# A change to a kernel

A Trainium2 kernel in Tile for eight cores. Each change is traced through the code before it is run; then its result is given, and at the end why.

## The inputs

From the reference program:

~~~python
kernel_name = 'mk_macaron_d1_jaxref_r8_fdc018'
_drawn_inputs = setup_float32
def setup_float32(seed: int=0):
    np.random.seed(seed)
    _w = jnp.asarray
    def _L0_attn_setup():
        import jax, jax.numpy as jnp
        import numpy as np
        D_MODEL = 256
        N_HEADS = 16
        HEAD_DIM = D_MODEL // N_HEADS
        key = jax.random.key(0)
        ks = jax.random.split(key, 5)
        b, l, d = (2, 256, D_MODEL)
        x = jax.random.normal(ks[0], (b, l, d), dtype=jnp.float32)
        s_qkv = 1.0 / np.sqrt(d)
        W_qkv = jax.random.uniform(ks[1], (3 * d, d), dtype=jnp.float32, minval=-s_qkv, maxval=s_qkv)
        b_qkv = jax.random.uniform(ks[2], (3 * d,), dtype=jnp.float32, minval=-s_qkv, maxval=s_qkv)
        W_out = jax.random.uniform(ks[3], (d, d), dtype=jnp.float32, minval=-s_qkv, maxval=s_qkv)
        b_out = jax.random.uniform(ks[4], (d,), dtype=jnp.float32, minval=-s_qkv, maxval=s_qkv)
        return {'x': x, 'W_qkv': W_qkv, 'b_qkv': b_qkv, 'W_out': W_out, 'b_out': b_out}
    _L0_attn_in = _L0_attn_setup()
    def _L0_ffn_setup():
        import jax, jax.numpy as jnp
        import numpy as np
        HIDDEN = 256
        N_EXPERTS = 8
        N_SHARED = 2
        TOP_K = 2
        MOE_FF = 176
        SHARED_FF = N_SHARED * MOE_FF
        SCALE = 2.5
        BATCH, SEQ = (2, 128)
        key = jax.random.key(0)
        ks = jax.random.split(key, 8)
        s = 0.02
        return {'hidden_states': jax.random.normal(ks[0], (BATCH, SEQ, HIDDEN), jnp.float32), 'gate_w': jax.random.normal(ks[1], (N_EXPERTS, HIDDEN), jnp.float32) * s, 'shared_wg': jax.random.normal(ks[2], (SHARED_FF, HIDDEN), jnp.float32) * s, 'shared_wu': jax.random.normal(ks[3], (SHARED_FF, HIDDEN), jnp.float32) * s, 'shared_wd': jax.random.normal(ks[4], (HIDDEN, SHARED_FF), jnp.float32) * s, 'exp_wg': jax.random.normal(ks[5], (N_EXPERTS, MOE_FF, HIDDEN), jnp.float32) * s, 'exp_wu': jax.random.normal(ks[6], (N_EXPERTS, MOE_FF, HIDDEN), jnp.float32) * s, 'exp_wd': jax.random.normal(ks[7], (N_EXPERTS, HIDDEN, MOE_FF), jnp.float32) * s}
    _L0_ffn_in = _L0_ffn_setup()
    _d = {'L0_attn_x': _L0_attn_in['x'], 'L0_attn_W_qkv': _L0_attn_in['W_qkv'], 'L0_attn_b_qkv': _L0_attn_in['b_qkv'], 'L0_attn_W_out': _L0_attn_in['W_out'], 'L0_attn_b_out': _L0_attn_in['b_out'], 'L0_ffn_gate_w': _L0_ffn_in['gate_w'], 'L0_ffn_shared_wg': _L0_ffn_in['shared_wg'], 'L0_ffn_shared_wu': _L0_ffn_in['shared_wu'], 'L0_ffn_shared_wd': _L0_ffn_in['shared_wd'], 'L0_ffn_exp_wg': _L0_ffn_in['exp_wg'], 'L0_ffn_exp_wu': _L0_ffn_in['exp_wu'], 'L0_ffn_exp_wd': _L0_ffn_in['exp_wd']}
    _x0 = _d['L0_attn_x']
    _d['L0_attn_x'] = jax.random.normal(jax.random.fold_in(jax.random.key(0), 1), (4, 1024, 256), dtype=_x0.dtype)
    del _x0
    return _d
def setup_float32(seed=0):
    import zlib
    import numpy as np
    out = dict(_drawn_inputs(seed))
    spreads = {}
    factors = {'L0_ffn_shared_wg': 2.873,
     'L0_ffn_shared_wu': 2.839,
     'L0_ffn_shared_wd': 2.84,
     'L0_ffn_gate_w': 3.099,
     'L0_ffn_exp_wg': 2.689}
    for name, (base, spread) in spreads.items():
        noise = np.random.default_rng([zlib.crc32(name.encode()), seed]).standard_normal(out[name].shape)
        drawn = base * np.exp(spread * noise) if base else spread * noise
        out[name] = jnp.asarray(drawn.astype(out[name].dtype))
    for name, factor in factors.items():
        out[name] = (out[name] * factor).astype(out[name].dtype)
    return out
def setup_inputs():
    return {k: jnp.asarray(v).astype(jnp.bfloat16) for k, v in setup_float32(0).items()}
~~~

## The kernel

This version passes the check below.

~~~python
import contextlib
import numpy as np
import ml_dtypes
from concourse import bass, mybir
from concourse.libnrt import (
    TRN2_NUM_CORES_PER_NODE,
    PhysicalAddress,
    get_dma_mask_from_physical,
    logical_to_physical_core_id,
)
NODE = TRN2_NUM_CORES_PER_NODE
F32 = mybir.dt.float32
BF16 = mybir.dt.bfloat16
ACT = mybir.ActivationFunctionType
ALU = mybir.AluOpType
POOL = mybir.EngineType.Pool
D = 256
T = 512
TT = 4
NE = 8
EF = 176
SF = 352
FE = NE * EF
FF = FE + SF
NF = 14
NH = 16
HD = 16
VA = HD + 1
EPS = 1e-5
KW = 2 * 4 * 128
VW = 4 * NH * VA
def input_shard_spec():
    return {"L0_attn_x": (("core_a", "core_b"), None, None)}
def _phys(arm, r):
    return logical_to_physical_core_id(arm.logical - arm.logical % 8 + r, arm.node_id_4, trn_type="TRN2")
def _send(cc, arm, dst_rank, dst, src, sem):
    d = _phys(arm, dst_rank)
    pa = PhysicalAddress.from_phys(d)
    mask = get_dma_mask_from_physical(_phys(arm, arm.logical % 8), d)
    cc.remote_dma(dst, src, remote_sem=sem, pid=pa.pnc, routing_id=pa.rid, dma_engine_mask=mask)
    return bin(mask).count("1")
def _total_at_0(arm):
    return sum(bin(get_dma_mask_from_physical(_phys(arm, r), _phys(arm, 0))).count("1") for r in range(8))
def kernel(tc, ins, outs):
    nc = tc.nc
    x_d = ins["L0_attn_x"]
    out_d = outs[0]
    ar = np.arange(128)
    big = np.float32(3e38)
    k32 = ar[:, None] % 32
    q32 = np.arange(32)[None, :]
    m_le = np.where(k32 <= q32, big, 0.0)
    m_lt = np.where(k32 < q32, big, 0.0)
    sel_np = np.zeros((128, 128), np.float32)
    for e in range(NE):
        sel_np[e, e * 16:(e + 1) * 16] = 1.0
    ca_np = np.concatenate([np.eye(128), m_le, sel_np], axis=1).astype(ml_dtypes.bfloat16)
    mk_np = np.stack([m_lt, m_le]).astype(ml_dtypes.bfloat16)
    cf_np = np.zeros((128, 10), np.float32)
    for h in range(4):
        cf_np[(ar % 64) // 16 == h, h] = 1.0
        cf_np[ar // 32 == h, 4 + h] = 1.0
    cf_np[:64, 8] = 0.25
    cf_np[64:, 9] = 0.25
    kk = (np.arange(4)[:, None, None] * 32 + np.zeros((1, 4, 1)) + np.arange(32)[None, None, :]).reshape(1, 512)
    md_np = np.full((2, 7, 128, 512), -1e30, np.float32)
    md_np[:, 0:3] = big
    md_np[0, 3] = np.where(kk < ar[:, None], big, -1e30)
    md_np[1, 3] = np.where(kk <= ar[:, None], big, -1e30)
    md_d = nc.inline_tensor(np.ascontiguousarray(md_np.astype(ml_dtypes.bfloat16)), name="md_const")
    ca_d = nc.inline_tensor(np.ascontiguousarray(ca_np), name="ca_const")
    mk_d = nc.inline_tensor(np.ascontiguousarray(mk_np), name="mk_const")
    cf_d = nc.inline_tensor(cf_np, name="cf_const")
    with (
        tc.sbuf_pool(name="const", bufs=1) as cp,
        tc.sbuf_pool(name="work", bufs=2) as wp,
        tc.psum_pool(name="ps", bufs=2) as pp,
        tc.manual_schedule(engines={POOL, mybir.EngineType.SP}),
        tc.tile_pool(name="dram", bufs=1, space=bass.MemoryType.DRAM) as dp,
    ):
        gates = {}
        last_act = [None]
        safe_path = [False]
        def after_gate(name):
            if safe_path[0]:
                return contextlib.nullcontext()
            return tc.issue_after(gates[name].ins) if name in gates else contextlib.nullcontext()
        def switch_table(name, table):
            with tc.issue_after(last_act[0].ins):
                gates[name] = nc.scalar.preload_act_table_set(table)
        def act_exp(out, in_):
            with after_gate("exp"):
                last_act[0] = nc.scalar.activation(out=out, in_=in_, func=ACT.Exp)
        def ps_g():
            return pp.tile([128, 2, 256], F32, name="pg", tag="pg", bufs=2, offset=0)
        def ps_u():
            return pp.tile([128, 2, 256], F32, name="pu", tag="pu", bufs=3, offset=4096)
        def ps_po():
            return pp.tile([128, 2, D], F32, name="po", tag="po", bufs=1, offset=10240)
        def ps_s():
            return pp.tile([128, 1024], F32, name="sp", tag="sp", bufs=2, offset=0)
        def ps_o():
            return pp.tile([128, NH, VA], F32, name="og", tag="og", bufs=2, offset=8192)
        def ps_m(shape, dt=F32):
            return pp.tile(shape, dt, name="pm", tag="pm", bufs=2, offset=12288)
        pid = nc.sync.partition_id()
        par = pid % 2
        nc.scalar.preload_act_table_set("silu_and_others")
        x0 = cp.tile([128, TT, D], BF16, name="x0")
        xv = x_d[0].rearrange("(t p two) d -> two p t d", two=2, p=128)
        nc.sync.dma_start(out=x0[:], in_=xv[bass.ds(par, 1)].rearrange("o p t d -> (o p) t d"))
        ca = cp.tile([128, 288], BF16, name="ca")
        nc.scalar.dma_start(out=ca[:], in_=ca_d[:, :])
        ident = ca[:, 0:128]
        mown = ca[:, 128:160]
        sell = ca[:, 160:288]
        gw = cp.tile([16, D], BF16, name="gw")
        nc.vector.memset(gw[:], 0.0)
        nc.scalar.dma_start(out=gw[0:NE, :], in_=ins["L0_ffn_gate_w"][:, :])
        cf = cp.tile([128, 10], F32, name="cf")
        nc.scalar.dma_start(out=cf[:], in_=cf_d[:, :])
        mask4, maskv, halfm = cf[:, 0:4], cf[:, 4:8], cf[:, 8:10]
        bcol = cp.tile([128, 6], BF16, name="bcol")
        nc.scalar.dma_start(out=bcol[:], in_=ins["L0_attn_b_qkv"][:].rearrange("(j p) -> p j", p=128))
        bo = cp.tile([128, D], BF16, name="bo")
        nc.scalar.dma_start(out=bo[:], in_=ins["L0_attn_b_out"][:].partition_broadcast(128))
        wdn = cp.tile([128, 2, FE], BF16, name="wdn", tag="wdn")
        wdp = cp.tile([128, 2, NF * 128], BF16, name="wdp", tag="wdp")
        wgT = cp.tile([128, 2, NF * 128], BF16, name="wgT")
        wuT = cp.tile([128, 2, NF * 128], BF16, name="wuT")
        for w in (wdp, wgT, wuT):
            nc.vector.memset(w[:, :, FF:NF * 128], 0.0)
        gwT = cp.tile([128, 2, 16], BF16, name="gwT")
        nc.sync.dma_start_transpose(out=wgT[:, :, FE:FF], in_=ins["L0_ffn_shared_wg"][:, :])
        nc.sync.dma_start_transpose(out=gwT[:], in_=gw[:])
        nc.sync.dma_start_transpose(out=wuT[:, :, FE:FF], in_=ins["L0_ffn_shared_wu"][:, :])
        eg = ins["L0_ffn_exp_wg"].rearrange("e f d -> (e f) d")
        eu = ins["L0_ffn_exp_wu"].rearrange("e f d -> (e f) d")
        for a, b in ((0, 3 * EF), (3 * EF, FE)):
            nc.sync.dma_start_transpose(out=wgT[:, :, a:b], in_=eg[a:b, :])
            nc.sync.dma_start_transpose(out=wuT[:, :, a:b], in_=eu[a:b, :])
        for dt in range(2):
            nc.sync.dma_start(
                out=wdn[:, dt, :].rearrange("p (e f) -> p e f", e=NE),
                in_=ins["L0_ffn_exp_wd"][:, dt * 128:(dt + 1) * 128, :].rearrange("e p f -> p e f"),
            )
        nc.sync.dma_start(
            out=wdp[:, :, FE:FF], in_=ins["L0_ffn_shared_wd"].rearrange("(j p) f -> p j f", p=128)
        )
        wqT = cp.tile([128, 2, 768], BF16, name="wqT")
        nc.sync.dma_start_transpose(out=wqT[:], in_=ins["L0_attn_W_qkv"][:, :])
        wdT = cp.tile([128, NF, D], BF16, name="wdT")
        wgL = cp.tile([128, 2, 3, 128], BF16, name="wgL")
        wuL = cp.tile([128, 2, 3, 128], BF16, name="wuL")
        for dt in range(2):
            v = wdn[:, dt, :].rearrange("p (e f) -> p e f", e=NE)
            nc.vector.tensor_copy(
                out=wdp[:, dt, 0:1024].rearrange("p (e c) -> p e c", e=NE), in_=v[:, :, 0:128]
            )
            nc.vector.tensor_copy(
                out=wdp[:, dt, 1024:FE].rearrange("p (j e c) -> p e j c", j=3, e=NE),
                in_=v[:, :, 128:EF].rearrange("p e (j c) -> p e j c", j=3),
            )
        for dt in range(2):
            nc.sync.dma_start_transpose(out=wdT[:, :, dt * 128:(dt + 1) * 128], in_=wdp[:, dt, :])
        woT = cp.tile([128, 2, D], BF16, name="woT")
        nc.sync.dma_start_transpose(out=woT[:], in_=ins["L0_attn_W_out"][:, :])
        mpar = cp.tile([128, 32], BF16, name="mpar")
        nc.sync.dma_start(out=mpar[:], in_=mk_d[bass.ds(par, 1)].rearrange("o p t -> (o p) t"))
        mhalf = cp.tile([128, 2], F32, name="mhalf")
        nc.gpsimd.memset(mhalf[:], -0.5)
        euler = cp.tile([128, TT, 2], F32, name="euler")
        nc.gpsimd.memset(euler[:], float(np.e))
        m8r = cp.tile([128, TT, 8], F32, name="m8r")
        wpad = cp.tile([128, TT, 128], BF16, name="wpad")
        nc.gpsimd.memset(wpad[:], 0.0)
        nc.gpsimd.memset(m8r[:], 3.0e38)
        kv = [cp.tile([128, KW + VW], BF16, name=f"kv{t}") for t in range(TT)]
        kvp = [cp.tile([128, KW + VW], BF16, name=f"kvp{t}") for t in range(TT)]
        pd = [cp.tile([128, 4, 4, 128], BF16, name=f"pd{i}") for i in range(2)]
        def kbd(b):
            return b[:, 0:KW].rearrange("p (j k h c) -> p j k h c", j=2, k=4, h=4)
        def vbd(b):
            return b[:, KW:KW + VW].rearrange("p (k h e) -> p k h e", k=16, h=4)
        def ln_stats(xt, t):
            st = wp.tile([128, 6], F32, name="st")
            mv = wp.tile([128, 2], F32, name="mv", bufs=4)
            rs = wp.tile([128, 1], F32, name="rs", bufs=4)
            nc.vector.bn_stats(out=st[:], in_=xt[:, t, :])
            nc.vector.bn_aggr(out=mv[:], in_=st[:])
            nc.vector.tensor_scalar(out=rs[:], in0=mv[:, 1:2], scalar1=EPS, scalar2=None, op0=ALU.add)
            nc.gpsimd.tensor_tensor(out=rs[:], in0=rs[:], in1=mhalf[:, 0:1], op=ALU.pow)
            return mv, rs
        def layernorm_tile(xt, t, dst, stats, copy=None):
            mv, rs = stats
            xn = wp.tile([128, D], BF16, name="xn")
            nc.vector.tensor_scalar(
                out=xn[:], in0=xt[:, t, :], scalar1=mv[:, 0:1], scalar2=rs[:], op0=ALU.subtract, op1=ALU.mult
            )
            tp = ps_m([128, 2, 128], BF16)
            for k in range(2):
                nc.tensor.transpose(tp[:, k, :], xn[:, k * 128:(k + 1) * 128], ident)
            if copy == "act":
                nc.scalar.activation(out=dst, in_=tp[:], func=ACT.Copy)
            else:
                nc.vector.tensor_copy(out=dst, in_=tp[:])
        def router_a(xT, ts, lp=None):
            n = len(ts)
            lg = ps_m([128, n, 16])
            for i, t in enumerate(ts):
                for k in range(2):
                    nc.tensor.matmul(
                        lg[:, i, :], lhsT=xT[:, k, t * 128:(t + 1) * 128], rhs=gwT[:, k, :],
                        start=(k == 0), stop=(k == 1),
                    )
            lgs = wp.tile([128, n, NE], F32, name="lgs")
            m8 = wp.tile([128, n, 8], F32, name="m8")
            sg = wp.tile([128, n, 2], F32, name="sg")
            rep = wp.tile([128, n, NE], F32, name="rep")
            isel = wp.tile([128, n, NE], F32, name="isel")
            is1 = wp.tile([128, n, NE], F32, name="is1")
            nc.vector.tensor_copy(out=lgs[:], in_=lg[:, :, 0:NE])
            for i in range(n):
                nc.vector.max(out=m8[:, i, :], in_=lgs[:, i, :])
            ng = wp.tile([128, n, 2], F32, name="ng")
            nc.vector.tensor_scalar(out=ng[:], in0=m8[:, :, 0:2], scalar1=-1.0, scalar2=None, op0=ALU.mult)
            nc.gpsimd.tensor_tensor(out=sg[:], in0=euler[:, 0:n, :], in1=ng[:], op=ALU.pow)
            nc.vector.tensor_copy(out=m8r[:, ts[0]:ts[0] + n, 0:2], in_=m8[:, :, 0:2])
            for i, t in enumerate(ts):
                nc.vector.match_replace(
                    out=rep[:, i, :], in_to_replace=m8r[:, t, :], in_values=lgs[:, i, :], imm_value=-3.0e38
                )
            nc.vector.tensor_tensor(out=isel[:], in0=lgs[:], in1=rep[:], op=ALU.not_equal)
            nc.vector.tensor_tensor(
                out=is1[:], in0=lgs[:], in1=m8[:, :, 0:1].broadcast_to([128, n, NE]), op=ALU.is_equal
            )
            return sg, isel, is1
        def router_b(ts, r):
            n = len(ts)
            sg, isel, is1 = r
            nc.vector.tensor_scalar(out=sg[:], in0=sg[:], scalar1=1.0, scalar2=None, op0=ALU.add)
            nc.vector.reciprocal(out=sg[:], in_=sg[:])
            sm = wp.tile([128, n, 1], F32, name="sm")
            nc.vector.scalar_tensor_tensor(
                out=sm[:], in0=sg[:, :, 0:1], scalar=1e-20, in1=sg[:, :, 1:2], op0=ALU.add, op1=ALU.add
            )
            nc.vector.reciprocal(out=sm[:], in_=sm[:])
            w2 = wp.tile([128, n, 2], F32, name="w2")
            nc.vector.scalar_tensor_tensor(
                out=w2[:], in0=sg[:], scalar=2.5, in1=sm[:].broadcast_to([128, n, 2]), op0=ALU.mult, op1=ALU.mult
            )
            dw = wp.tile([128, n, 1], F32, name="dw")
            nc.vector.tensor_tensor(out=dw[:], in0=w2[:, :, 0:1], in1=w2[:, :, 1:2], op=ALU.subtract)
            wv = wp.tile([128, n, NE], F32, name="wv")
            nc.vector.tensor_tensor(out=wv[:], in0=is1[:], in1=dw[:].broadcast_to([128, n, NE]), op=ALU.mult)
            nc.vector.tensor_tensor(
                out=wv[:], in0=wv[:], in1=w2[:, :, 1:2].broadcast_to([128, n, NE]), op=ALU.add
            )
            nc.vector.tensor_tensor(out=wpad[:, ts[0]:ts[0] + n, 0:NE], in0=wv[:], in1=isel[:], op=ALU.mult)
        def weights_bcast(ts, wball=None):
            n = len(ts) * 128
            tw = ps_m([128, n], BF16)
            for i, t in enumerate(ts):
                nc.tensor.transpose(tw[:, i * 128:(i + 1) * 128], wpad[:, t, :], ident)
            wT = wp.tile([128, n], BF16, name="wT")
            nc.vector.tensor_copy(out=wT[:], in_=tw[:])
            scr = dp.tile([NE, n], BF16, name="scr", tag=f"scr{n}", bufs=2)
            nc.sync.dma_start(out=scr[:], in_=wT[0:NE, :])
            if wball is None:
                wball = cp.tile([128, 9, n], BF16, name=f"wball{n}", tag=f"wball{n}", bufs=2 if n > 128 else 1)
            nc.sync.dma_start(
                out=wball[:, 0:8, :], in_=scr[:].rearrange("e t -> (e t)").partition_broadcast(128)
            )
            wl = ps_m([128, n])
            nc.tensor.matmul(wl[:], lhsT=sell, rhs=wT[:], start=True, stop=True)
            nc.vector.tensor_copy(out=wball[:, 8, :], in_=wl[:])
            return wball
        def weights_pe(ts, wball=None):
            n = len(ts) * 128
            wr = wp.tile([128, len(ts), NE, 16], BF16, name="wr")
            nc.vector.tensor_copy(
                out=wr[:], in_=wpad[:, ts[0]:ts[0] + len(ts), 0:NE].unsqueeze(3).broadcast_to(
                    [128, len(ts), NE, 16]
                )
            )
            if wball is None:
                wball = cp.tile([128, 9, n], BF16, name=f"wball{n}", tag=f"wball{n}", bufs=2 if n > 128 else 1)
            for e0 in range(0, 9, 2):
                es = list(range(e0, min(e0 + 2, 9)))
                wps = ps_m([128, 2, n])
                for j, e in enumerate(es):
                    for i, t in enumerate(ts):
                        lhsT = wpad[:, t, e:e + 1].broadcast_to([128, 128]) if e < 8 else wr[:, i].rearrange(
                            "p e c -> p (e c)"
                        )
                        nc.tensor.matmul(
                            wps[:, j, i * 128:(i + 1) * 128], lhsT=lhsT, rhs=ident, start=True, stop=True
                        )
                nc.scalar.activation(out=wball[:, e0:e0 + len(es), :], in_=wps[:, 0:len(es), :], func=ACT.Copy)
            return wball
        PAIRS = [(11, 12), (13, 0), (1, 2), (3, 4), (5, 6), (7, 8), (9, 10)]
        NP = len(PAIRS)
        def lhs_up(w, wl, k, f):
            if f < 8:
                return w[:, k, f * EF:f * EF + 128]
            if f < 11:
                return wl[:, k, f - 8, :]
            return w[:, k, FE + (f - 11) * 128:FE + (f - 10) * 128]
        def up(xT, hf, p, h):
            g, u = ps_g(), ps_u()
            for ps, w, wl in ((g, wgT, wgL), (u, wuT, wuL)):
                for i, f in enumerate(PAIRS[p]):
                    for k in range(2):
                        nc.tensor.matmul(
                            ps[:, i, :], lhsT=lhs_up(w, wl, k, f), rhs=xT[:, k, hf * 256:(hf + 1) * 256],
                            start=(k == 0), stop=(k == 1), skip_group_check=True,
                        )
            s = wp.tile([128, 2, 256], BF16, name="s", bufs=3)
            with after_gate("silu"):
                silu = nc.scalar.activation(out=s[:], in_=g[:], func=ACT.Silu)
            if not safe_path[0]:
                last_act[0] = silu
            nc.vector.tensor_tensor(out=h[:, 2 * p:2 * p + 2, :], in0=u[:], in1=s[:], op=ALU.mult)
        def gate(h, p, wball):
            if p == 0:
                return
            if p == 1:
                ho, wo = h[:, 3, :], wball[:, 0, :]
            elif p == 6:
                ho, wo = h[:, 12:14, :], wball[:, 8:9, :].broadcast_to([128, 2, 256])
            else:
                ho, wo = h[:, 2 * p:2 * p + 2, :], wball[:, 2 * p - 3:2 * p - 1, :]
            nc.vector.tensor_tensor(out=ho, in0=ho, in1=wo, op=ALU.mult)
        def down(h, p, po):
            for t in range(2):
                for i, f in enumerate(PAIRS[p]):
                    nc.tensor.matmul(
                        po[:, t, :], lhsT=h[:, 2 * p + i, t * 128:(t + 1) * 128], rhs=wdT[:, f, :],
                        start=(p == 0 and i == 0 and t == 0), stop=(p == NP - 1 and i == 1),
                        skip_group_check=True,
                    )
        def new_h():
            return cp.tile([128, NF, 256], BF16, name="h", tag="h", bufs=2)
        xnT = cp.tile([128, 2, T], BF16, name="xnT")
        sts = [ln_stats(x0, t) for t in range(TT)]
        for t in range(TT):
            layernorm_tile(x0, t, xnT[:, :, t * 128:(t + 1) * 128], sts[t], copy="act")
        x1 = cp.tile([128, TT, D], F32, name="x1")
        x1b = cp.tile([128, TT, D], F32, name="x1b")
        x2 = cp.tile([128, TT, D], F32, name="x2")
        xaT = cp.tile([128, 2, T], BF16, name="xaT")
        xcT = cp.tile([128, 2, T], BF16, name="xcT")
        qpad = cp.tile([128, 2, 2, T], BF16, name="qpad")
        cvec = cp.tile([128, D], F32, name="cvec")
        bq = cp.tile([128, 6], F32, name="bq")
        bqh = cp.tile([128, 2, 2], F32, name="bqh")
        hA, hB = new_h(), new_h()
        ALLT = list(range(TT))
        rt = router_a(xnT, ALLT)
        up(xnT, 0, 0, hA)
        router_b(ALLT, rt)
        wb1all = cp.tile([128, 9, T], BF16, name="wb1all", tag="wball")
        wbA, wbB = wb1all[:, :, 0:256], wb1all[:, :, 256:512]
        weights_pe([0, 1], wbA)
        weights_bcast([2, 3], wbB)
        up(xnT, 0, 1, hA)
        for w, wl in ((wgT, wgL), (wuT, wuL)):
            for k in range(2):
                nc.vector.tensor_copy(
                    out=wl[:, k].rearrange("p j (e c) -> p e j c", e=NE),
                    in_=w[:, k, 0:FE].rearrange("p (e f) -> p e f", e=NE)[:, :, 128:EF].rearrange(
                        "p e (j c) -> p e j c", j=3
                    ),
                )
        up(xnT, 0, 2, hA)
        up(xnT, 0, 3, hA)
        for i in range(2):
            for j in range(1, 4):
                nc.gpsimd.memset(pd[i][:, j, :, 0:32 * j], 0.0)
        for t in range(TT):
            nc.vector.tensor_copy(
                out=vbd(kv[t])[:, :, :, HD:VA],
                in_=maskv.unsqueeze(1).unsqueeze(3).broadcast_to([128, 16, 4, 1]),
            )
        nc.vector.tensor_copy(out=bq[:], in_=bcol[:])
        for j in range(2):
            nc.vector.tensor_scalar(
                out=bqh[:, j, :], in0=halfm, scalar1=bq[:, j:j + 1], scalar2=None, op0=ALU.mult
            )
        cctx = tc.collective(
            replica_groups=[list(range(8))], shared_outs=[b[:] for b in kvp], sems=TT, alternate_barrier_sems=True
        )
        cc = cctx.__enter__()
        for p in range(4, NP):
            up(xnT, 0, p, hA)
        def prep_steps(t, po):
            ts = slice(t * 128, (t + 1) * 128)
            early = t < 2
            st = {}
            def s0():
                nc.vector.scalar_tensor_tensor(
                    out=x1[:, t, :], in0=po[:, t % 2, :], scalar=0.5, in1=x0[:, t, :], op0=ALU.mult, op1=ALU.add
                )
                st["s"] = ln_stats(x1, t)
            def s1():
                layernorm_tile(x1, t, xaT[:, :, ts], st["s"], copy="act" if early else None)
                st["xrep"] = xrep = wp.tile([128, 2, 4, 4, 32], BF16, name="xrep")
                for k in range(2):
                    nc.gpsimd.tensor_copy(
                        out=xrep[:, k],
                        in_=xaT[:, k, ts].rearrange("p (b c) -> p b c", b=4).unsqueeze(2).broadcast_to(
                            [128, 4, 4, 32]
                        ),
                    )
            def s2():
                qk = ps_m([128, 4, 128])
                for jj in (2, 3, 0, 1):
                    for k in range(2):
                        nc.tensor.matmul(
                            qk[:, jj, :], lhsT=wqT[:, k, jj * 128:(jj + 1) * 128], rhs=xaT[:, k, ts],
                            start=(k == 0), stop=(k == 1),
                        )
                ksb = wp.tile([128, 2, 128], BF16, name="ksb")
                for j in range(2):
                    nc.scalar.activation(
                        out=ksb[:, j, :], in_=qk[:, 2 + j, :], func=ACT.Identity, bias=bq[:, 2 + j:3 + j]
                    )
                for hh in range(4):
                    nc.vector.tensor_scalar(
                        out=kbd(kv[t])[:, :, :, hh, :], in0=ksb[:].rearrange("p j (k c) -> p j k c", k=4),
                        scalar1=mask4[:, hh:hh + 1], scalar2=None, op0=ALU.mult,
                    )
                for j in range(2):
                    for hf in range(2):
                        if early:
                            nc.scalar.activation(
                                out=qpad[:, j, hf, ts], in_=qk[:, j, :], func=ACT.Identity,
                                bias=bqh[:, j, hf:hf + 1], scale=halfm[:, hf:hf + 1],
                            )
                        else:
                            nc.vector.tensor_scalar(
                                out=qpad[:, j, hf, ts], in0=qk[:, j, :], scalar1=bq[:, j:j + 1],
                                scalar2=halfm[:, hf:hf + 1], op0=ALU.add, op1=ALU.mult,
                            )
            def sv(half):
                vps = ps_m([128, 2 * D])
                for i in range(2):
                    kb = 2 * half + i
                    for k in range(2):
                        nc.tensor.matmul(
                            vps[:, i * D:(i + 1) * D],
                            lhsT=st["xrep"][:, k, kb].rearrange("p h c -> p (h c)"),
                            rhs=wqT[:, k, 2 * D:3 * D], start=(k == 0), stop=(k == 1),
                        )
                vd = vbd(kv[t])[:, 8 * half:8 * half + 8, :, 0:HD]
                vs = vps[:].rearrange("p (k h e) -> p k h e", k=8, h=4)
                if early and half == 0:
                    for hh in range(4):
                        nc.scalar.activation(
                            out=vd[:, :, hh, :], in_=vs[:, :, hh, :], func=ACT.Copy, scale=maskv[:, hh:hh + 1]
                        )
                else:
                    nc.vector.tensor_tensor(
                        out=vd, in0=vs, in1=maskv.unsqueeze(1).unsqueeze(3).broadcast_to([128, 8, 4, HD]),
                        op=ALU.mult,
                    )
            def s3():
                sv(0)
            def s4():
                sv(1)
                n = 0
                for arm in tc.SwitchCoreId([POOL], n=4 * NODE):
                    n = _send(cc, arm, (arm.logical % 8) ^ 1, kvp[t][:], kv[t][:], cc.sems[t])
                cc.wait_inc(cc.sems[t], n, acquire=[kvp[t][:]])
            return [s0, s1, s2, s3, s4]
        def cvec_step():
            cvp = ps_m([128, D])
            for j in range(2):
                nc.tensor.matmul(
                    cvp[:], lhsT=bcol[:, 4 + j:5 + j].broadcast_to([128, 128]), rhs=woT[:, j, :],
                    start=(j == 0), stop=(j == 1),
                )
            nc.vector.tensor_tensor(out=cvec[:], in0=cvp[:], in1=bo[:], op=ALU.add)
        def x1b_step(t):
            nc.vector.tensor_tensor(out=x1b[:, t, :], in0=x1[:, t, :], in1=cvec[:], op=ALU.add)
        poA = ps_po()
        up(xnT, 1, 0, hB)
        for p in range(3):
            gate(hA, p, wbA)
        up(xnT, 1, 1, hB)
        down(hA, 0, poA)
        down(hA, 1, poA)
        gate(hA, 3, wbA)
        gate(hA, 4, wbA)
        up(xnT, 1, 2, hB)
        down(hA, 2, poA)
        down(hA, 3, poA)
        gate(hA, 5, wbA)
        gate(hA, 6, wbA)
        up(xnT, 1, 3, hB)
        down(hA, 4, poA)
        down(hA, 5, poA)
        down(hA, 6, poA)
        p0, p1 = prep_steps(0, poA), prep_steps(1, poA)
        p0[0]()
        p1[0]()
        poB = ps_po()
        gate(hB, 1, wbB)
        gate(hB, 2, wbB)
        up(xnT, 1, 4, hB)
        p0[1]()
        p1[1]()
        gate(hB, 3, wbB)
        up(xnT, 1, 5, hB)
        down(hB, 0, poB)
        p0[2]()
        gate(hB, 4, wbB)
        up(xnT, 1, 6, hB)
        switch_table("exp", "exp_and_others")
        p1[2]()
        gate(hB, 5, wbB)
        p0[3]()
        down(hB, 1, poB)
        p0[4]()
        gate(hB, 6, wbB)
        cvec_step()
        og = {}
        og_first = {}
        def smm(sp, c, w, src, g, kb, q0):
            nc.tensor.matmul(
                sp[:, c:c + w],
                lhsT=(kv if src == 0 else kvp)[kb // 4][:, 0:KW].rearrange("p (j k c) -> p j k c", j=2, k=4)[
                    :, g // 2, kb % 4, :
                ],
                rhs=qpad[:, g // 2, g % 2, q0:q0 + w], start=True, stop=True, skip_group_check=True,
            )
        def pv(lhsT, src, g, kb, qt):
            if qt not in og:
                og[qt] = ps_o()
                og_first[qt] = True
            nc.tensor.matmul(
                og[qt][:, g * 4:(g + 1) * 4, :], lhsT=lhsT,
                rhs=vbd((kv if src == 0 else kvp)[kb // 4])[:, (kb % 4) * 4 + g, :, :],
                start=og_first[qt], stop=False, skip_group_check=True,
            )
            og_first[qt] = False
        def units_of(src, qt, pdt):
            q0 = qt * 128
            msk = mown if src == 0 else mpar[:]
            fulls = [(g, kb) for kb in range(4 * qt) for g in range(4)]
            def mask(j):
                dv = pdt[:, j, :, j * 32:(j + 1) * 32]
                nc.vector.tensor_tensor(
                    out=dv, in0=dv, in1=msk.unsqueeze(1).broadcast_to([128, 4, 32]), op=ALU.min
                )
            def diag(js, rest):
                sp = {}
                widths = [128 - 32 * j for j in js]
                offs = [0, 512] if js[0] == 0 else [0, 256]
                def S():
                    sp[0] = t = ps_s()
                    for j, w, o in zip(js, widths, offs):
                        for g in range(4):
                            smm(t, o + g * w, w, src, g, 4 * qt + j, q0 + 32 * j)
                    for i, (g, kb) in enumerate(rest):
                        smm(t, 512 + i * 128, 128, src, g, kb, q0)
                def E():
                    t = sp[0]
                    for j, w, o in zip(js, widths, offs):
                        act_exp(pdt[:, j, :, 32 * j:128], t[:, o:o + 4 * w].rearrange("p (g c) -> p g c", g=4))
                        mask(j)
                    if rest:
                        sp[1] = pt = wp.tile([128, 1024], BF16, name="pt", bufs=4)
                        n = len(rest) * 128
                        act_exp(pt[:, 0:n], t[:, 512:512 + n])
                def V():
                    for i, (g, kb) in enumerate(rest):
                        pv(sp[1][:, i * 128:(i + 1) * 128], src, g, kb, qt)
                    for j in js:
                        for g in range(4):
                            pv(pdt[:, j, g, :], src, g, 4 * qt + j, qt)
                return S, E, V
            def full(blocks):
                sp = {}
                def S():
                    sp[0] = t = ps_s()
                    for i, (g, kb) in enumerate(blocks):
                        smm(t, i * 128, 128, src, g, kb, q0)
                def E():
                    sp[1] = pt = wp.tile([128, 1024], BF16, name="pt", bufs=4)
                    n = len(blocks) * 128
                    act_exp(pt[:, 0:n], sp[0][:, 0:n])
                def V():
                    for i, (g, kb) in enumerate(blocks):
                        pv(sp[1][:, i * 128:(i + 1) * 128], src, g, kb, qt)
                return S, E, V
            us = [diag((0, 1), []), diag((2, 3), fulls[:4])]
            todo = fulls[4:]
            while todo:
                us.append(full(todo[:8]))
                todo = todo[8:]
            return us
        mv3 = {}
        rls = cp.tile([128, TT, NH, 1], F32, name="rls")
        ones = cp.tile([128, 1], BF16, name="ones")
        nc.gpsimd.memset(ones[:], 1.0)
        nbad = cp.tile([1, 1], mybir.dt.int32, name="nbad")
        def count_bad():
            rlf = rls[:].rearrange("p t h o -> p (t h o)")
            rc = wp.tile([128, TT * NH], F32, name="rc")
            bad = wp.tile([128, TT * NH], BF16, name="bad")
            nc.vector.tensor_scalar(out=rc[:], in0=rlf, scalar1=1e-30, scalar2=1e18, op0=ALU.max, op1=ALU.min)
            nc.vector.tensor_tensor(out=bad[:], in0=rlf, in1=rc[:], op=ALU.not_equal)
            cnt = ps_m([1, TT * NH])
            nc.tensor.matmul(
                cnt[:], lhsT=ones[:], rhs=bad[:], start=True, stop=True
            )
            nc.vector.tensor_reduce(out=nbad[:], in_=cnt[:], axis=mybir.AxisListType.X, op=ALU.max)
        def true_max_path(po, wb):
            AX = mybir.AxisListType
            safe_path[0] = True
            kvd = dp.tile([2 * TT, 128, KW + VW], BF16, name="kvd")
            for n in range(2 * TT):
                nc.sync.dma_start(out=kvd[n], in_=(kv if n < TT else kvp)[n % TT][:])
            md = cp.tile([128, 2 * TT, 512], BF16, name="md", tag="wdp")
            mx = cp.tile([128, NH], F32, name="mx")
            oacc = cp.tile([128, NH, VA], F32, name="oacc")
            kst = cp.tile([128, KW + VW], BF16, name="kst", tag="wdn")
            zero = cp.tile([128, 256], BF16, name="zero")
            xq = cp.tile([128, 1, D], F32, name="xq")
            xqT = cp.tile([128, 2, 128], BF16, name="xqT")
            nc.vector.memset(zero[:], 0.0)
            def scores(g, n, qt):
                sp = ps_u()
                spf = sp[:].rearrange("p a b -> p (a b)")
                nc.tensor.matmul(
                    spf, lhsT=qpad[:].rearrange("p j f t -> p (j f t)")[:, bass.ds(g * 512 + qt * 128, 128)],
                    rhs=kst[:, bass.ds((g // 2) * 512, 512)], start=True, stop=True,
                )
                sc = wp.tile([128, 4, 4, 32], F32, name="sc", bufs=1)
                nc.vector.tensor_tensor(
                    out=sc[:].rearrange("p k h c -> p (k h c)"), in0=spf,
                    in1=md[:, bass.ds(n, 1), :].rearrange("p o c -> p (o c)"), op=ALU.min,
                )
                return sc
            with tc.For_i(0, TT, 1) as qt:
                nc.sync.dma_start(
                    out=md[:, 0:TT, :], in_=md_d[1, bass.ds(3 - qt, TT)].rearrange("t p c -> p t c")
                )
                nc.sync.dma_start(
                    out=md[:, TT:2 * TT, :],
                    in_=md_d[bass.ds(par, 1), bass.ds(3 - qt, TT)].rearrange("o t p c -> p (o t) c"),
                )
                nc.vector.memset(mx[:], -3e38)
                nc.vector.memset(oacc[:], 0.0)
                with tc.For_i(0, 2 * TT, 1) as n:
                    nc.sync.dma_start(out=kst[:], in_=kvd[bass.ds(n, 1)].rearrange("o p c -> (o p) c"))
                    mn = wp.tile([128, NH], F32, name="mn")
                    for g in range(4):
                        sc = scores(g, n, qt)
                        nc.vector.tensor_reduce(
                            out=mn[:, 4 * g:4 * g + 4].unsqueeze(2), in_=sc[:].rearrange("p k h c -> p h k c"),
                            axis=AX.XY, op=ALU.max,
                        )
                    nc.vector.tensor_tensor(out=mx[:], in0=mx[:], in1=mn[:], op=ALU.max)
                with tc.For_i(0, 2 * TT, 1) as n:
                    nc.sync.dma_start(out=kst[:], in_=kvd[bass.ds(n, 1)].rearrange("o p c -> (o p) c"))
                    with tc.For_i(0, 4, 1) as g:
                        sc = scores(g, n, qt)
                        pe = wp.tile([128, 4, 128], BF16, name="pe", bufs=1)
                        nc.vector.tensor_tensor(
                            out=sc[:], in0=sc[:],
                            in1=mx[:, bass.ds(g * 4, 4)].unsqueeze(1).unsqueeze(3).broadcast_to([128, 4, 4, 32]),
                            op=ALU.subtract,
                        )
                        nc.scalar.activation(
                            out=pe[:].rearrange("p k c -> p (k c)"), in_=sc[:].rearrange("p k h c -> p (k h c)"),
                            func=ACT.Exp,
                        )
                        tp = pp.tile([128, 4, 128], BF16, name="pg", tag="pg", bufs=2, offset=0)
                        for kb in range(4):
                            nc.tensor.transpose(tp[:, kb, :], pe[:, kb, :], ident)
                        pt = wp.tile([128, 1024], BF16, name="pt", bufs=4)
                        nc.vector.tensor_copy(out=pt[:, 0:512], in_=tp[:].rearrange("p k q -> p (k q)"))
                        o = ps_m([128, 4, VA])
                        vv = kst[:, KW:KW + VW].rearrange("p (k g) -> p k g", k=4)
                        for kb in range(4):
                            nc.tensor.matmul(
                                o[:].rearrange("p h e -> p (h e)"), lhsT=pt[:, kb * 128:(kb + 1) * 128], rhs=vv[:, kb, bass.ds(g * 4 * VA, 4 * VA)],
                                start=(kb == 0), stop=(kb == 3),
                            )
                        oa = oacc[:, bass.ds(g * 4, 4), :]
                        nc.vector.tensor_tensor(out=oa, in0=oa, in1=o[:], op=ALU.add)
                rl = wp.tile([128, NH, 1], F32, name="rl")
                nc.vector.reciprocal(out=rl[:], in_=oacc[:, :, HD:VA])
                on = wp.tile([128, NH, HD], BF16, name="on")
                nc.vector.tensor_tensor(
                    out=on[:], in0=oacc[:, :, 0:HD], in1=rl[:].broadcast_to([128, NH, HD]), op=ALU.mult
                )
                onf = on[:].rearrange("p h e -> p (h e)")
                tp = ps_m([128, 2, 128], BF16)
                for k in range(2):
                    nc.tensor.transpose(tp[:, k, :], onf[:, k * 128:(k + 1) * 128], ident)
                onT = wp.tile([128, 2, 128], BF16, name="onT")
                nc.vector.tensor_copy(out=onT[:], in_=tp[:])
                pa = ps_m([128, D])
                for k in range(2):
                    nc.tensor.matmul(pa[:], lhsT=onT[:, k, :], rhs=woT[:, k, :], start=(k == 0), stop=(k == 1))
                nc.vector.tensor_tensor(
                    out=xq[:, 0, :], in0=pa[:], in1=x1b[:, bass.ds(qt, 1), :].rearrange("p o d -> p (o d)"),
                    op=ALU.add,
                )
                nc.vector.tensor_copy(out=x2[:, bass.ds(qt, 1), :], in_=xq[:])
                layernorm_tile(xq, 0, xqT[:], ln_stats(xq, 0))
                nc.vector.tensor_copy(out=xcT[:, :, bass.ds(qt * 128, 128)], in_=xqT[:])
                router_b([0], router_a(xqT, [0]))
                wq = weights_bcast([0])
                nc.vector.tensor_copy(out=wb[:, :, bass.ds(qt * 128, 128)], in_=wq[:])
            for t in range(2):
                nc.tensor.matmul(
                    po[:, t, :], lhsT=zero[:, 0:128], rhs=zero[:], start=(t == 0), stop=False, skip_group_check=True
                )
            def ffn_tile(lg, lu, f, we):
                g, u = ps_g(), ps_u()
                for ps, lw in ((g, lg), (u, lu)):
                    for k in range(2):
                        nc.tensor.matmul(
                            ps[:, 0, :], lhsT=lw(k), rhs=xcT[:, k, 0:256], start=(k == 0), stop=(k == 1)
                        )
                sl = wp.tile([128, 256], BF16, name="sl")
                ht = wp.tile([128, 256], BF16, name="ht")
                nc.scalar.activation(out=sl[:], in_=g[:, 0, :], func=ACT.Silu)
                nc.vector.tensor_tensor(out=ht[:], in0=u[:, 0, :], in1=sl[:], op=ALU.mult)
                if we is not None:
                    nc.vector.tensor_tensor(
                        out=ht[:], in0=ht[:], in1=wb[:, we, 0:256].rearrange("p o c -> p (o c)"), op=ALU.mult
                    )
                for t in range(2):
                    nc.tensor.matmul(
                        po[:, t, :], lhsT=ht[:, t * 128:(t + 1) * 128],
                        rhs=wdT[:, bass.ds(f, 1), :].rearrange("p o d -> p (o d)"),
                        start=False, stop=False, skip_group_check=True,
                    )
            with tc.For_i(0, NE, 1) as f:
                ffn_tile(
                    lambda k: wgT[:, k, bass.ds(f * EF, 128)], lambda k: wuT[:, k, bass.ds(f * EF, 128)],
                    f, bass.ds(f, 1),
                )
            with tc.For_i(0, 3, 1) as f:
                ffn_tile(
                    lambda k: wgL[:, k, bass.ds(f, 1), :].rearrange("p o c -> p (o c)"),
                    lambda k: wuL[:, k, bass.ds(f, 1), :].rearrange("p o c -> p (o c)"),
                    f + 8, slice(8, 9),
                )
            with tc.For_i(0, 3, 1) as f:
                ffn_tile(
                    lambda k: wgT[:, k, bass.ds(f * 128 + FE, 128)], lambda k: wuT[:, k, bass.ds(f * 128 + FE, 128)],
                    f + 11, None,
                )
            safe_path[0] = False
        def finish_steps(qt):
            st = {}
            def f0():
                o = og[qt]
                rl = wp.tile([128, NH, 1], F32, name="rl") if safe_path[0] else rls[:, qt]
                nc.vector.reciprocal(out=rl[:], in_=o[:, :, HD:VA])
                st["on"] = on = wp.tile([128, NH, HD], BF16, name="on")
                nc.vector.tensor_tensor(
                    out=on[:], in0=o[:, :, 0:HD], in1=rl[:].broadcast_to([128, NH, HD]), op=ALU.mult
                )
            def f1():
                onf = st["on"][:].rearrange("p h e -> p (h e)")
                tp = ps_m([128, 2, 128], BF16)
                for k in range(2):
                    nc.tensor.transpose(tp[:, k, :], onf[:, k * 128:(k + 1) * 128], ident)
                st["onT"] = onT = wp.tile([128, 2, 128], BF16, name="onT")
                nc.vector.tensor_copy(out=onT[:], in_=tp[:])
            def f2():
                pa = ps_m([128, D])
                for k in range(2):
                    nc.tensor.matmul(
                        pa[:], lhsT=st["onT"][:, k, :], rhs=woT[:, k, :], start=(k == 0), stop=(k == 1)
                    )
                nc.vector.tensor_tensor(out=x2[:, qt, :], in0=pa[:], in1=x1b[:, qt, :], op=ALU.add)
                mv3[qt] = ln_stats(x2, qt)
            def f3():
                layernorm_tile(x2, qt, xcT[:, :, qt * 128:(qt + 1) * 128], mv3[qt])
            return [f0, f1, f2, f3]
        phases = [(0, 0), (0, 1), (1, 0), (1, 1), (0, 2), (0, 3), (1, 2), (1, 3)]
        units, last = [], {}
        for n, (src, qt) in enumerate(phases):
            units += units_of(src, qt, pd[n % 2])
            last[(src, qt)] = len(units) - 1
        NU = len(units)
        p2, p3 = prep_steps(2, poB), prep_steps(3, poB)
        fill = {i: [] for i in range(NU + 8)}
        def add(i, *fs):
            fill[i].extend(fs)
        add(0, lambda: down(hB, 2, poB), p1[3])
        add(1, lambda: down(hB, 3, poB), p1[4])
        add(2, lambda: down(hB, 4, poB), lambda: down(hB, 5, poB), lambda: down(hB, 6, poB), p2[0], p3[0])
        add(3, lambda: x1b_step(0))
        add(4, p2[1], p3[1], lambda: x1b_step(1))
        add(5, p2[2])
        add(6, p2[3], p3[2])
        add(7, p2[4])
        add(8, p3[3])
        add(9, p3[4])
        add(10, lambda: x1b_step(2))
        add(11, lambda: x1b_step(3))
        for qt in range(3):
            base = last[(1, qt)] + 1
            for k, f in enumerate(finish_steps(qt)):
                add(base + k, f)
        rts = {}
        wb2all = cp.tile([128, 9, T], BF16, name="wb2all", tag="wball")
        wb2 = [wb2all[:, :, 0:256], wb2all[:, :, 256:512]]
        add(last[(1, 1)] + 5, lambda: rts.__setitem__(0, router_a(xcT, [0, 1])))
        add(last[(1, 1)] + 6, lambda: router_b([0, 1], rts[0]))
        add(last[(1, 1)] + 9, lambda: weights_bcast([0, 1], wb2[0]))
        def run(i):
            for f in fill.get(i, ()):
                f()
        units[0][0]()
        units[1][0]()
        units[0][1]()
        for i in range(NU + 1):
            if i + 2 < NU:
                units[i + 2][0]()
            if i + 1 < NU:
                units[i + 1][1]()
            if 0 <= i - 1:
                units[i - 1][2]()
            run(i)
        assert not any(fill[i] for i in range(NU + 1, NU + 8))
        y = [cp.tile([128, D], BF16, name=f"y{t}") for t in range(TT)]
        gath = [cp.tile([128, 8, D], BF16, name=f"gath{t}") for t in range(TT)]
        ov = out_d.rearrange("b (t p two) d -> t p b (two d)", two=2, p=128)
        switch_table("silu", "silu_and_others")
        f3 = finish_steps(3)
        h2A, h2B = new_h(), new_h()
        for f in f3:
            f()
        rt = router_a(xcT, [2, 3])
        router_b([2, 3], rt)
        poA = ps_po()
        up(xcT, 0, 0, h2A)
        up(xcT, 0, 1, h2A)
        gate(h2A, 1, wb2[0])
        up(xcT, 0, 2, h2A)
        gate(h2A, 2, wb2[0])
        down(h2A, 0, poA)
        weights_pe([2, 3], wb2[1])
        count_bad()
        up(xcT, 0, 3, h2A)
        gate(h2A, 3, wb2[0])
        down(h2A, 1, poA)
        up(xcT, 0, 4, h2A)
        cctx.__exit__(None, None, None)
        with tc.collective(
            replica_groups=[list(range(8))], shared_outs=[g[:] for g in gath], sems=TT, alternate_barrier_sems=True
        ) as cc:
            def emit(t, po):
                nc.vector.scalar_tensor_tensor(
                    out=y[t][:], in0=po[:, t % 2, :], scalar=0.5, in1=x2[:, t, :], op0=ALU.mult, op1=ALU.add
                )
                for arm in tc.SwitchCoreId([POOL], n=4 * NODE):
                    r = arm.logical % 8
                    _send(cc, arm, 0, gath[t][:, r, :], y[t][:], cc.sems[t])
            gate(h2A, 4, wb2[0])
            down(h2A, 2, poA)
            up(xcT, 0, 5, h2A)
            gate(h2A, 5, wb2[0])
            down(h2A, 3, poA)
            up(xcT, 0, 6, h2A)
            gate(h2A, 6, wb2[0])
            down(h2A, 4, poA)
            up(xcT, 1, 0, h2B)
            down(h2A, 5, poA)
            up(xcT, 1, 1, h2B)
            down(h2A, 6, poA)
            count = nc.values_load(nbad[:], min_val=0, max_val=128)
            with tc.If(count > 0):
                true_max_path(poA, wb2all)
            emit(0, poA)
            emit(1, poA)
            up(xcT, 1, 2, h2B)
            poB = ps_po()
            gate(h2B, 1, wb2[1])
            gate(h2B, 2, wb2[1])
            up(xcT, 1, 3, h2B)
            gate(h2B, 3, wb2[1])
            down(h2B, 0, poB)
            down(h2B, 1, poB)
            up(xcT, 1, 4, h2B)
            gate(h2B, 4, wb2[1])
            down(h2B, 2, poB)
            up(xcT, 1, 5, h2B)
            gate(h2B, 5, wb2[1])
            down(h2B, 3, poB)
            up(xcT, 1, 6, h2B)
            gate(h2B, 6, wb2[1])
            down(h2B, 4, poB)
            down(h2B, 5, poB)
            down(h2B, 6, poB)
            emit(2, poB)
            emit(3, poB)
            for arm in tc.SwitchCoreId([POOL], n=4 * NODE):
                if arm.logical % 8 == 0:
                    for t in range(TT):
                        cc.wait_inc(cc.sems[t], _total_at_0(arm), acquire=[gath[t][:]])
        for t in range(TT):
            nc.sync.dma_start(
                out=ov[t], in_=gath[t][:].rearrange("p (b two) d -> p b (two d)", two=2), cond=(pid == 0)
            )
~~~

## The check

Each version is built for the chip and then run in the instruction-level simulator with its race detector on. The run must end, and the outputs must be finite and agree with the reference within bounds. A version can fail by a data race, a semaphore race, a deadlock, NaN or inf, wrong values, a read of memory that it has not written, or a refusal by the build. The simulator fills memory that was never written with NaN and refuses most reads of bytes that still belong to an earlier tile. Tile gives a tile its slot at its first write; tiles of one tag take their slots in the order in which the code first writes them, while other ready work may be reordered; a deadlock over slots is found when the kernel is built.

## Change 1, to the kernel above

~~~diff
--- before.py
+++ after.py
@@ -811,13 +811,13 @@
         for qt in range(3):
             base = last[(1, qt)] + 1
             for k, f in enumerate(finish_steps(qt)):
-                add(base + k, f)
+                add(base + (0, 2, 3, 5)[k], f)
         rts = {}
         wb2all = cp.tile([128, 9, T], BF16, name="wb2all", tag="wball")
         wb2 = [wb2all[:, :, 0:256], wb2all[:, :, 256:512]]
-        add(last[(1, 1)] + 5, lambda: rts.__setitem__(0, router_a(xcT, [0, 1])))
-        add(last[(1, 1)] + 6, lambda: router_b([0, 1], rts[0]))
-        add(last[(1, 1)] + 9, lambda: weights_bcast([0, 1], wb2[0]))
+        add(last[(1, 1)] + 7, lambda: rts.__setitem__(0, router_a(xcT, [0, 1])))
+        add(last[(1, 1)] + 8, lambda: router_b([0, 1], rts[0]))
+        add(last[(1, 1)] + 11, lambda: weights_bcast([0, 1], wb2[0]))
         def run(i):
             for f in fill.get(i, ()):
                 f()
~~~

### Trace

1. Hunks.
   - Finish hunk: `add(base + (0, 2, 3, 5)[k], f)` moves f1, f2 and f3 of tiles 0..2 later by 1, 1 and 2. Touched: tiles `on`, `onT`, `xn`, `mv`, `rs`, PSUM tag `pm`, and `x2`, `xcT`.
   - Router hunk: `router_a`, `router_b` and `weights_bcast` for [0, 1] each move two later. Touched: `lgs`, `sg`, `isel`, `is1`, `wpad`, `scr`, `wb2all`.

2. Unit numbers. `units_of` gives 2 diagonal units plus ceil((16*qt-4)/8) full ones: 2, 4, 6, 8 for qt 0..3.
   - The phases occupy 0-1, 2-5, 6-7, 8-11, 12-17, 18-25, 26-31 and 32-39, so NU = 40.
   - `last` is 7, 11 and 31 for (1,0), (1,1) and (1,2), giving bases 8, 12 and 32.
   - New slots: tile 0 at 8, 10, 11, 13; tile 1 at 12, 14, 15, 17; tile 2 at 32, 34, 35, 37.
   - The router calls land at 18, 19 and 22.

3. Is any step lost, or caught by the assertion? The loop covers i = 0..40 and the largest key is 37. `assert not any(fill[i] for i in range(NU + 1, NU + 8))` sees empty lists. The index tuple has four entries for four steps. Closed.

4. Does the router read `xcT` before it is written? `router_a(xcT, [0, 1])` at 18 needs tile 0's f3 (13) and tile 1's f3 (17). Both are earlier in the code, so the reads get real producers. With the router left at 16 it would have preceded tile 1's f3 at 17; the second hunk covers that. `rts[0]` is set at 18 and read by `router_b` at 19; `wpad` is filled at 19 and read at 22. Closed by `add(last[(1, 1)] + 7, ...)`.

5. Accumulators: does a later finish hold an `og` slot too long? The tag has two buffers.
   - og[0] is first written at i=1 and og[1] at i=3.
   - og[2] is first written at i=13, from unit 12; og[3] at i=19, from unit 18.
   - The only reader of an accumulator is f0, through `o = og[qt]`, and f0 stays at offset 0: i = 8, 12, 32.
   - At i=8, `units[i - 1][2]()` issues unit 7's last products before `run(i)`, so f0 follows the full sum. og[0] is free by 8 and og[1] by 12, before their successors. Closed.

6. Rotating SBUF tiles with longer lives.
   - `on` (2 buffers): written at 8, read at 10; next written at 12, read at 14; then 32 and 34. At most one is live.
   - `onT`: 10 to 11, 14 to 15, 34 to 35.
   - `mv`, `rs` (4 buffers): tile 0 from 11 to 13, tile 1 from 15 to 17, tile 2 from 35 to 37. The p2 and p3 statistics from i=2 are consumed at 4. No fifth allocation overlaps a live one.
   - `isel`, `is1` and `sg` live from 18 to 19, with no other router call between.
   No first write waits for a reader that the code places after it.

7. PSUM tag `pm`, two buffers at offset 12288. Each of f1, f2, f3, `router_a`, `weights_bcast` and the prep steps allocates and evacuates inside its own call, so no `pm` tile lives across a moved boundary. In `weights_bcast` `tw` and `wl` are two tiles, and `tw` is copied to `wT` before `wl`'s matmul. Closed.

8. Manually ordered queues. Pool carries the `pow` of f2 and of the router, plus the waits in `s4`.
   - p3[4], with `cc.wait_inc(cc.sems[t], n, acquire=[kvp[t][:]])`, stays at 9. Tile 0's `pow` moves from 10 to 11, still behind it. The following sequence keeps its order: tile 1 at 15, router at 18, tile 2 at 35.
   - Could the Pool wait for the peer need something now later? The send needs `kv[3]`, made by p3 steps up to 9, none of which depends on a finish step. No cycle.
   - SP gets only the two `weights_bcast` DMAs, from 20 to 22, with no other SP work in the loop. `scr` is written and then read through tracked tiles. Closed.

9. Other operands. f2 reads `x1b[:, qt, :]`, written at 3, 4, 10 and 11; tiles 0, 1 and 2 are used at 11, 15 and 35. `wb2all` shares tag `wball` with `wb1all`, whose last reader `gate(hB, 6, wbB)` precedes the loop. The first gate using `wb2[0]` comes after the loop, past 22. `rls[:, qt]` is written in f0, unmoved, before `count_bad`.

10. After the loop, `router_a(xcT, [2, 3])` needs tile 2's f3, now at 37, inside the loop. `switch_table("silu", ...)` depends on the last exp; the moved steps use Vector, TensorE, Pool and SP, with no ScalarE activation, since `layernorm_tile` there has `copy` unset. No arithmetic or operand shape changes, so legality and SBUF space are untouched.

11. Forecast: a pure respacing in which every producer still precedes its consumer and no slot is held past its successor's need. The riskiest access is the router's read of tile 1 in `xcT`, closed by the move to `last[(1, 1)] + 7` = 18 against f3 at 17. The version should pass.

Verdict before the run: it passes the check (chance of passing: 96 in 100).

### Result

The version passed the check.

## Why change 1 passed

A near version read memory that it had not written, or went out of bounds:

~~~text
concourse.bass_interp.WorkerFailure: Worker process crashed during simulation: 1 (exit code 1), 2 (exit code 1), 3 (exit code 1), 4 (exit code 1), 5 (exit code 1), 6 (exit code 1), 7 (exit code 1), 8 (exit code 1)
Worker 1 raised RuntimeError: Attempt to read data for sbuf tensor xcT_231 (id: 58) accessed memory that's uninitialized
(The other workers' errors are in this exception's `raised`, and on stderr.)
~~~

From that version to this one:

~~~diff
--- before.py
+++ after.py
@@ -816,7 +816,7 @@
         wb2all = cp.tile([128, 9, T], BF16, name="wb2all", tag="wball")
         wb2 = [wb2all[:, :, 0:256], wb2all[:, :, 256:512]]
-        add(last[(1, 1)] + 5, lambda: rts.__setitem__(0, router_a(xcT, [0, 1])))
-        add(last[(1, 1)] + 6, lambda: router_b([0, 1], rts[0]))
-        add(last[(1, 1)] + 9, lambda: weights_bcast([0, 1], wb2[0]))
+        add(last[(1, 1)] + 7, lambda: rts.__setitem__(0, router_a(xcT, [0, 1])))
+        add(last[(1, 1)] + 8, lambda: router_b([0, 1], rts[0]))
+        add(last[(1, 1)] + 11, lambda: weights_bcast([0, 1], wb2[0]))
         def run(i):
             for f in fill.get(i, ()):
~~~

The respacing could most easily have broken at the router's read of `xcT` for tile 1. `(0, 2, 3, 5)[k]` puts that tile's last step, which writes columns 128..255, at 12 + 5 = 17. `router_a(xcT, [0, 1])` multiplies columns 0..255, so it must be issued later. `add(last[(1, 1)] + 7, ...)` issues it at 18, and tile 0's columns are written at 13.

The rule comes from the code and the message: `run(i)` issues the fills in index order, and a read issued before any write of its bytes has no writer to wait for.

The near version has the same finish offsets but `last[(1, 1)] + 5`, so its router is issued at 16, one slot before that write. Its run stopped with "Attempt to read data for sbuf tensor xcT_231 (id: 58) accessed memory that's uninitialized". The message names the tensor; the columns and the instruction follow from the slots. In the kernel before the change the write stood at 15 and the router at 16.

`router_b` at 19 and `weights_bcast` at 22 follow the router in the order their data needs. The accumulators keep their release points, because `f0` stays at 8, 12 and 32.

On a chip. No chip run of this version is shown, and a pass in the simulator leaves that open.

The trace in hindsight. The forecast was right. Step 4 decided it: it set 18 against 17 and named the router at 16 as the fault that the second hunk avoids, which is what the near run shows.

Step 8 is false where, of `cc.wait_inc`, it says Pool carries "the waits in `s4`" and where it speaks of "the Pool wait for the peer"; tile 0's `pow` is behind p3[4] and its sends, as the step says, but behind no Pool wait for the count of that `cc.wait_inc`. By default `cc.wait_inc` only declares the expected count and holds no engine; later reads and writes of `kvp[t]` on this core wait for it. Pool carries the sends there. The slots 9, 10 to 11, 15, 18 and 35 recount correctly, and the finding of no cycle stands.

The pass settles, for the checker, the slot doubts of steps 5 to 7. No step rested on left-out lines.

To carry over. When steps placed by slot number are respaced, recompute the slot of each producer's last write and of every reader placed by its own constant, here `xcT` at 17 against the router at 18, and check that the shared accumulators are still read before their successors' first writes.
